# A change to a kernel

A Trainium2 kernel in raw Bass. Each change is traced through the code before it is run; then its result is given, and at the end why.

## The inputs

From the reference program:

~~~python
kernel_name = 'mk_gnn_resnorm_d1_gnn_r8_d41a4d'
_drawn_inputs = setup_inputs
def setup_inputs(seed: int=0):
    np.random.seed(seed)
    _w = jnp.asarray
    def _rec_inputs():
        import jax
        import jax.numpy as jnp
        _gk = jax.random.key(seed)
        x = -0.0001978 + 0.9998 * jax.random.normal(jax.random.fold_in(_gk, 1), (12500, 64), jnp.float32)
        _s = jax.random.randint(jax.random.fold_in(_gk, 2), (100000,), 0, 12500, jnp.int32)
        _d = jax.random.randint(jax.random.fold_in(_gk, 3), (100000,), 0, 12500, jnp.int32)
        _loop = jnp.arange(12500, dtype=jnp.int32)
        src = jnp.concatenate([_s, _d, _loop])
        dst = jnp.concatenate([_d, _s, _loop])
        _o = jnp.argsort(dst, stable=True)
        src = src[_o]
        dst = dst[_o]
        edge_attr_64 = 5.93493e-05 + 1.00006 * jax.random.normal(jax.random.fold_in(_gk, 11), (212500, 64), jnp.float32)
        return (x, src, dst, edge_attr_64)
    x, src, dst, edge_attr_64 = _rec_inputs()
    def _L0_gnn_setup():
        import jax, jax.numpy as jnp
        import numpy as np
        N = 12500
        E = 150000
        D = 64
        def leaky_relu(x, slope=0.2):
            return jnp.where(x >= 0, x, slope * x)
        key = jax.random.key(seed)
        ks = jax.random.split(key, 10)
        indices = jax.random.randint(ks[0], (2, E), 0, N, dtype=jnp.int64)
        features = jax.random.normal(ks[1], (N, D), dtype=jnp.float32)
        e_r = jax.random.normal(ks[2], (E, D), dtype=jnp.float32)
        s = 1.0 / np.sqrt(D)
        W1_w = jax.random.normal(ks[3], (D, D), dtype=jnp.float32) * s
        W1_b = jax.random.normal(ks[4], (D,), dtype=jnp.float32) * s
        W2_w = jax.random.normal(ks[5], (D, D), dtype=jnp.float32) * s
        W2_b = jax.random.normal(ks[6], (D,), dtype=jnp.float32) * s
        Watt_w = jax.random.normal(ks[7], (D, D), dtype=jnp.float32) * s
        Watt_b = jax.random.normal(ks[8], (D,), dtype=jnp.float32) * s
        return {'indices': indices, 'features': features, 'e_r': e_r, 'num_nodes': N, 'W1_w': W1_w, 'W1_b': W1_b, 'W2_w': W2_w, 'W2_b': W2_b, 'Watt_w': Watt_w, 'Watt_b': Watt_b}
    _L0_gnn_all = _L0_gnn_setup()
    _L0_gnn_in = {k: v for k, v in _L0_gnn_all.items() if k in ('W1_w', 'W1_b', 'W2_w', 'W2_b', 'Watt_w', 'Watt_b')}
    del _L0_gnn_all
    return {'x': x, 'src': src, 'dst': dst, 'edge_attr_64': edge_attr_64, 'L0_gnn_W1_w': _L0_gnn_in['W1_w'], 'L0_gnn_W1_b': _L0_gnn_in['W1_b'], 'L0_gnn_W2_w': _L0_gnn_in['W2_w'], 'L0_gnn_W2_b': _L0_gnn_in['W2_b'], 'L0_gnn_Watt_w': _L0_gnn_in['Watt_w'], 'L0_gnn_Watt_b': _L0_gnn_in['Watt_b']}
def setup_inputs(seed=0):
    import zlib
    import numpy as np
    out = dict(_drawn_inputs(seed))
    spreads = {}
    factors = {'L0_gnn_Watt_b': 4.767}
    for name, (base, spread) in spreads.items():
        noise = np.random.default_rng([zlib.crc32(name.encode()), seed]).standard_normal(out[name].shape)
        drawn = base * np.exp(spread * noise) if base else spread * noise
        out[name] = jnp.asarray(drawn.astype(out[name].dtype))
    for name, factor in factors.items():
        out[name] = (out[name] * factor).astype(out[name].dtype)
    return out
~~~

## The kernel

This version passes the check below. Parts that the changes do not touch are left out, as marked.

~~~python
from collections import namedtuple
from contextlib import ExitStack
import concourse.bass as bass
from concourse import mybir
ALU = mybir.AluOpType
ACT = mybir.ActivationFunctionType
AX = mybir.AxisListType
F32 = mybir.dt.float32
BF16 = mybir.dt.bfloat16
I32 = mybir.dt.int32
P = 128
TILES = 15
CHUNK = 4
BUFS = 4
SEARCH_ROW = 1700
STEP = 8
PIECES = 4
MASKED = float(2 ** 100)
FAR = MASKED
LOWEST = -3.0e38
SLOPE = 0.2
EPS_ALPHA = 1e-9
EPS_NORM = 1e-5
Block = namedtuple("Block", "n four two fours twos known")
def at_block(turn, k):
    return Block(turn * BUFS + k, k % BUFS, k % 2, turn + k // BUFS, turn * 2 + k // 2, isinstance(turn, int))
def gnn_layer(nc, x, src, dst, edge_attr, w1, b1, w2, b2, watt, batt, out):
    N, D = x.shape
    E, = src.shape
    BLOCKS = (N + P - 1) // P
    LAST = BLOCKS - 1
    LAST_NODES = N - LAST * P
    W = TILES * P
    WINDOWS = (E + W - 1) // W
    FINAL = WINDOWS - 1
    ROWS = E // SEARCH_ROW
    CHUNKS = [range(a, min(a + CHUNK, TILES)) for a in range(0, TILES, CHUNK)]
    NC = len(CHUNKS)
    PIECE_CHUNKS = [range(a, min(a + 2, NC)) for a in range(0, NC, 2)]
    NP = len(PIECE_CHUNKS)
    ROW = 2 * P
    STEPS = [range(a, min(a + STEP, BLOCKS)) for a in range(0, BLOCKS, STEP)]
    EARLY_STEPS = [(w, c) for w in range(2) for c in range(NC)]
    HEAD_STEPS = len(STEPS) + len(EARLY_STEPS)
    CHECK_STEP, FALLS_STEP, BRANCH_STEP = 5, 9, 10
    PIECE = STEP * (len(STEPS) // PIECES)
    TURNS = (FINAL - 2) // BUFS
    EARLY = LAST - 4
    DEVIATED = [(0, EARLY), (EARLY, LAST), (LAST, BLOCKS)]
    POOLED = [(0, EARLY // 2), (EARLY // 2, EARLY)]
    NORMED = [(EARLY, LAST), (LAST, BLOCKS)]
    SCALE = D ** -0.5
    LANES = ROWS
    STATE = D + 2
    assert BLOCKS * P + P >= N + LANES and (BLOCKS - (PIECES - 1) * PIECE) * STATE <= TILES * (2 * D + 1)
    assert D == 64 and ROWS * SEARCH_ROW == E and BLOCKS % 2 == 0 and TURNS * BUFS + 1 < FINAL
    assert (BLOCKS - (PIECES - 1) * PIECE) * D <= TILES * (2 * D + 1) and BUFS == PIECES
    assert BLOCKS <= P and ROWS <= P and W <= E and LAST_NODES > 0 and NP == 2
    with ExitStack() as ctx:
        def sb(name, shape, dt=F32):
            return ctx.enter_context(nc.sbuf_tensor(name, shape, dt))
        def bank(name, dt=F32):
            return ctx.enter_context(nc.psum_tensor(name, [P, 512 * 4 // mybir.dt.size(dt)], dt))
        def sem(name):
            return ctx.enter_context(nc.semaphore(name))
        def by_chunk(name):
            return [sem(f"{name}_{c}") for c in range(NC)]
        def by_piece(name):
            return [sem(f"{name}_{p}") for p in range(NP)]
        table = nc.dram_tensor("table", (N, 2 * D), F32, kind="Internal").ap()
        state = nc.dram_tensor("state", (BLOCKS * P + P, STATE), F32, kind="Internal").ap()
# ... lines 72 to 113 left out
        xw = [sb(f"xw{k}", [P, D]) for k in range(BUFS)]
# ... lines 115 to 144 left out
        z1 = sb("z1", [P, D])
# ... lines 146 to 158 left out
        def by_partition(t):
            return t[0:LAST * P, :].rearrange("(p b) d -> p b d", p=P)
        falling = hotT[0][:, :, :].rearrange("p g n -> p (g n)")[:, 0:SEARCH_ROW - 1]
        taken = [0]
        def part(width, dt=F32):
            taken[0] += width
            view = spare[0:LANES, taken[0] - width:taken[0]]
            return view if dt is F32 else view.bitcast(dt)
# ... lines 167 to 178 left out
        ps_acc = bank("ps_acc")
# ... lines 180 to 221 left out
        gathered = [[sem(f"gathered{k}_{c}") for c in range(NC)] for k in range(BUFS)]
        row_in = [sem(f"row_in{k}") for k in range(2)]
        h_in = [sem(f"h_in{k}") for k in range(2)]
        xw_in = [sem(f"xw_in{k}") for k in range(BUFS)]
# ... lines 226 to 248 left out
        summed = by_piece("summed")
        h_neigh_done = sem("h_neigh_done")
        sp_done = sem("sp_done")
        spT_ps = sem("spT_ps")
        spT_sb = sem("spT_sb")
        out_ps = sem("out_ps")
        y_done = sem("y_done")
        own = {name: sem(f"dve_{name}") for name in
               ("rel", "base", "score", "fwd", "bwd", "row", "gap", "first", "last",
                "sum", "den", "rden", "z1", "z2", "y", "bn", "aggr", "rstd", "own")}
        g_lower_set, g_fresh = scored[0], scored[1]
        g_in = edge_in[0], row_in[0], row_in[1]
        g_got = gathered[2][0:3]
        g_put = gathered[3][0]
        g_back = edge_in[1]
        g_added, g_tanh_done = added[0], tanh_done[0]
        g_wide, g_wide_ps = runs_done, rows_ps
        g_args, g_exps = arg_done, weights_done[0]
        g_sent_done, g_sums_ps, g_new_done = row_done, back_ps, hot_ps[0]
        g_own = own["rel"]
        std_ready = sem("std_ready")
        rstd_ready = sem("rstd_ready")
        centred = sem("centred")
        normed = sem("normed")
        pool_centred = sem("pool_centred")
        pool_normed = sem("pool_normed")
        stored = sem("stored")
        block = ctx.enter_context(nc.Block())
        def head_shape(s):
            if s < len(STEPS):
                return P, len(STEPS[s]) * D
            return D, len(CHUNKS[EARLY_STEPS[s - len(STEPS)][1]]) * P
        def pipeline(e, step):
            def turn(t, k):
                step(*(at_block(t, k + j) for j in (-3, -2, -1, 0, 1, 2)))
            for k in range(-1, BUFS):
                turn(0, k)
            with e.Fori(1, TURNS) as t:
                for k in range(BUFS):
                    turn(t, k)
            for k in range(TURNS * BUFS, WINDOWS + 3):
                turn(0, k)
        def exists(b):
            return not b.known or 0 <= b.n < WINDOWS
        def carried(b):
            return not b.known or 0 < b.n < FINAL
        def edge_at(b):
            return E - W if b.known and b.n == FINAL else b.n * W
        def follows(b, n):
            return not b.known or b.n >= n
        def cols(c):
            return CHUNKS[c][0], CHUNKS[c][-1] + 1
        def piece(p):
            return CHUNKS[PIECE_CHUNKS[p][0]][0], CHUNKS[PIECE_CHUNKS[p][-1]][-1] + 1
        def expanded(g):
            k = g % (2 * CHUNK)
            return ps_hd[g // (2 * CHUNK)][:, k * D:(k + 1) * D]
        def node_rows(t, b, a, z):
            return t[:, bass.ds(b.n, 1), a:z].rearrange("p a d -> p (a d)")
        def normalise(e, a, z, centred, normed, count):
            y = hx[:, a:z, 0:D]
            e.tensor_tensor(y, y, stats[:, a:z, 0:1].to_broadcast([P, z - a, D]), ALU.subtract).then_inc(centred, 1)
            e.wait_ge(centred, count)
            e.tensor_tensor(y, y, rstd[:, a:z].rearrange("p (b a) -> p b a", a=1).to_broadcast([P, z - a, D]),
                            ALU.mult).then_inc(normed, 1)
        def is_general(e):
            e.wait_ge(windows_ready, 1)
            return e.value_load(general_i[0:1, 0:1], min_val=0, max_val=2 * E) > 0
        def piece_blocks(e, body):
            for k in range(PIECES):
                a, z = k * PIECE, (k + 1) * PIECE if k < PIECES - 1 else BLOCKS
                with e.Fori(0, z - a) as i:
                    body(Block(i + a, 0, 0, 0, 0, False), k, i)
        @block.sync
        def _(sp):
            def load_x(k):
                a, z = k * PIECE, (k + 1) * PIECE if k < PIECES - 1 else LAST
                sp.dma_start(x_piece[k][:, 0:z - a, :], by_partition(x)[:, a:z, :]).then_inc(x_in[k], 16)
# ... lines 327 to 339 left out
            for tile, vector in ((b1_bc, b1), (b2_bc, b2)):
                sp.dma_start(tile[:, :], vector.rearrange("(a d) -> a d", a=1).to_broadcast([P, D]))\
                    .then_inc(bias_in, 16)
            def load_indices(b):
                o = edge_at(b)
                for tile, vector in ((src_i[b.four], src), (dst_i[b.four], dst)):
                    sp.dma_start(tile[:, :], vector[bass.ds(o, W)].rearrange("(p g) -> p g", g=TILES))\
                        .then_inc(index_in[b.four], 16)
            sp.wait_ge(old_set, 1)
            sp.dma_start(out[N - P:N, :], y_old[:, :]).then_inc(stored, 16)
# ... lines 350 to 356 left out
            def base_at(b):
                return sp.value_load(base_i[0:1, b.n:b.n + 1] if b.known else base_i[0:1, bass.ds(b.n, 1)],
                                     min_val=0, max_val=N - P)
            def load_edges(b):
                sp.dma_start(edge[b.two][:, :, :],
                             edge_attr[bass.ds(edge_at(b), W), :].rearrange("(p g) d -> p g d", g=TILES))\
                    .then_inc(edge_in[b.two], 16)
# ... lines 364 to 379 left out
            def load_h(b, n):
                sp.dma_start(hw[b.two][:, :], table[bass.ds(n, P), 0:D]).then_inc(h_in[b.two], 16)
            def load_nodes(b, n):
                sp.dma_start(xw[b.four][:, :], x[bass.ds(n, P), :]).then_inc(xw_in[b.four], 16)
            def store_nodes(b, n):
                sp.wait_ge(stored, 16 * (b.n + 1))
                sp.wait_ge(y_done, b.n + 1)
                sp.dma_start(out[bass.ds(n, P), :], y_out[b.two][:, :]).then_inc(stored, 16)
                if b.known and b.n == FINAL - 1:
                    sp.wait_ge(stored, 16 * (FINAL + 1))
                    sp.dma_start(y_old[:, :], out[N - P:N, :]).then_inc(old_in, 16)
            def step(third, before, prev, b, nxt, ahead):
                stores_at = base_at(third) if exists(third) else None
                nodes_at = base_at(b) if exists(b) else None
                h_at = base_at(ahead) if exists(ahead) and follows(ahead, 2) else None
                if exists(nxt):
                    if follows(nxt, 2):
                        sp.wait_ge(consts, 5)
                        sp.wait_ge(scored[NC - 1], nxt.n - 1)
                    load_edges(nxt)
                if exists(b):
                    if follows(b, 2):
                        sp.wait_ge(consts, 5)
                        sp.wait_ge(ids_set, b.n - 1)
                    load_row(b)
                    if follows(b, BUFS):
                        sp.wait_ge(consts, 5)
                        sp.wait_ge(y_done, b.n - (BUFS - 1))
                    load_nodes(b, nodes_at)
                if exists(ahead) and follows(ahead, 2):
                    sp.wait_ge(consts, 5)
                    sp.wait_ge(h_left_set, ahead.n - 1)
                    load_indices(ahead)
                    load_h(ahead, h_at)
                if exists(third):
                    store_nodes(third, stores_at)
            def general_tile(t):
                sp.wait_ge(g_put, (t + 1) * 16)
                sp.dma_start(g_edge, edge_attr.rearrange("(p c) d -> p c d", p=LANES)[:, bass.ds(t, 1), :]
                             .rearrange("p c d -> p (c d)")).then_inc(g_in[0], 16)
                for k, tile, vector in ((1, g_src, src), (2, g_dst, dst)):
                    sp.dma_start(tile, vector.rearrange("(p c) -> p c", p=LANES)[:, bass.ds(t, 1)],
                                 allow_slow_non_contiguous=True).then_inc(g_in[k], 16)
            with sp.If(is_general(sp)):
                with sp.Fori(0, E // LANES) as t:
                    general_tile(t)
                sp.wait_ge(g_put, (E // LANES + 1) * 16)
                for k in range(PIECES):
                    a, z = k * PIECE, (k + 1) * PIECE if k < PIECES - 1 else LAST
# ... lines 429 to 431 left out
                def store(a, z):
                    sp.dma_start(by_partition(out)[:, a:z, :], hx[:, a:z, 0:D])\
                        .then_inc(stored, 16)
# ... lines 435 to 443 left out
            with sp.Else():
                sp.wait_ge(table_out, 16 * (len(STEPS) + 1))
                for n in range(2):
                    load_h(at_block(0, n), base_at(at_block(0, n)))
                pipeline(sp, step)
                sp.wait_ge(stored, 16 * (WINDOWS + 1))
        @block.gpsimd
        def _(pool):
            pool.memset(watt2[:, :], 0.0).then_inc(consts, 1)
            pool.memset(x_piece[PIECES - 1][:, LAST - (PIECES - 1) * PIECE, :], 0.0).then_inc(consts, 1)
            pool.iota(number_i[:, :], pattern=[[0, 1]], base=0, channel_multiplier=1).then_inc(consts, 1)
            pool.memset(ident[:, :], 0.0).then_inc(consts, 1)
            pool.wait_ge(consts, 4)
            pool.affine_select(out=ident[:, :], in_=ident[:, :], compare_op=ALU.not_equal, fill=1.0,
                               base=0, pattern=[[-1, P]], channel_multiplier=1).then_inc(consts, 1)
            for b in (at_block(0, n) for n in range(2)):
                pool.wait_ge(index_in[b.four], 32)
                for c, tiles in enumerate(CHUNKS):
                    for g in tiles:
                        pool.indirect_dma_start(got[b.four][:, g, D:2 * D], None, x,
                                                bass.IndirectOffsetOnAxis(ap=src_i[b.four][:, g:g + 1], axis=0))\
                            .then_inc(gathered[b.four][c], 16)
            pool.wait_ge(consts, 5)
            def gather(third, before, prev, b, nxt, ahead):
                if not exists(b) or not follows(b, 2):
                    return
                freed, loaded = b.n - (BUFS - 1), (b.fours + 1) * 32
                if not b.known:
                    freed, loaded = pool.to_reg(freed), pool.to_reg(loaded)
                    pool.wait_ge(consts, 5)
                pool.wait_ge(index_in[b.four], loaded)
                for c, tiles in enumerate(CHUNKS):
                    if c % 2 == 0 and follows(b, BUFS):
                        pool.wait_ge(consts, 5)
                        pool.wait_ge(summed[c // 2], freed)
                    for g in tiles:
                        pool.indirect_dma_start(got[b.four][:, g, 0:2 * D], None, table,
                                                bass.IndirectOffsetOnAxis(ap=src_i[b.four][:, g:g + 1], axis=0))\
                            .then_inc(gathered[b.four][c], 16)
            def general_tile(t):
                def rows(k, tile, source, index):
                    pool.indirect_dma_start(tile, None, source, bass.IndirectOffsetOnAxis(ap=index, axis=0),
                                            bounds_check=source.shape[0] - 1, oob_is_err=True).then_inc(g_got[k], 16)
                loads, tiles = pool.to_reg((t + 1) * 16), pool.to_reg(t + 1)
                pool.wait_ge(consts, 5)
                pool.wait_ge(g_in[1], loads)
                pool.wait_ge(g_in[2], loads)
                rows(0, g_source, table, g_src)
                rows(1, g_target, table, g_dst)
                rows(2, g_old, state, g_dst)
                pool.wait_ge(consts, 5)
                pool.wait_ge(g_new_done, tiles)
                pool.indirect_dma_start(state, bass.IndirectOffsetOnAxis(ap=g_to, axis=0), g_new, None,
                                        bounds_check=state.shape[0] - 1, oob_is_err=True).then_inc(g_put, 16)
            with pool.If(is_general(pool)):
                pool.wait_ge(table_out, 16 * (len(STEPS) + 1))
# ... lines 500 to 505 left out
                pool.dma_start(state.rearrange("(p c) d -> p c d", p=P),
                               state_piece[0][:, 0:1, :].to_broadcast([P, BLOCKS + 1, STATE])).then_inc(g_put, 16)
                pool.wait_ge(g_put, 16)
                with pool.Fori(0, E // LANES) as t:
                    general_tile(t)
                pool.wait_ge(rstd_ready, 1)
                for k, (a, z) in enumerate(POOLED):
                    normalise(pool, a, z, pool_centred, pool_normed, k + 1)
            with pool.Else():
                pool.wait_ge(table_out, 16 * (len(STEPS) + 1))
                pipeline(pool, gather)
        @block.scalar
        def _(act):
            def load_indices(b):
                o = edge_at(b)
                for tile, vector in ((src_i[b.four], src), (dst_i[b.four], dst)):
                    act.dma_start(tile[:, :], vector[bass.ds(o, W)].rearrange("(p g) -> p g", g=TILES))\
                        .then_inc(index_in[b.four], 16)
            for n in range(2):
                load_indices(at_block(0, n))
            act.dma_start(batt_bc[:, :], batt.rearrange("(a d) -> a d", a=1).to_broadcast([P, D])).then_inc(batt_in, 16)
            act.dma_start(rows_i[0:ROWS, :], dst.rearrange("(r c) -> r c", r=ROWS)).then_inc(rows_in, 16)
            act.dma_start(next_first[0:ROWS - 1, :], dst.rearrange("(r c) -> r c", r=ROWS)[1:ROWS, 0:1],
                          allow_slow_non_contiguous=True).then_inc(next_in, 16)
            act.wait_ge(w_ps, 1)
            act.activation(watt2T[:, :], ps_misc[:, 0:P], ACT.Copy).then_inc(w_sb, 1)
            def copy_xT(s):
                p, n = head_shape(s)
                act.wait_ge(xT_ps, s + 1)
                if s >= 2:
                    act.wait_ge(h_ps, s - 1)
                act.activation(xT[s % 2][0:p, 0:n], ps_hd[s % 2][0:p, 0:n], ACT.Copy).then_inc(xT_sb, 1)
            def place_x(k):
                act.wait_ge(x_in[k], 16 if k < PIECES - 1 else 32)
                a, z = k * PIECE, (k + 1) * PIECE if k < PIECES - 1 else BLOCKS
                act.activation(hx[:, a:z, D:2 * D], x_piece[k][:, :, :], ACT.Copy).then_inc(x_set, 1)
            for s in range(HEAD_STEPS):
                copy_xT(s)
                if s % (PIECE // STEP) == 0 and s // (PIECE // STEP) < PIECES:
                    place_x(s // (PIECE // STEP))
            act.wait_ge(w_ps, 2)
            act.activation(w12T[:, :], ps_misc[:, 0:D], ACT.Copy).then_inc(w_sb, 1)
            def copy_hot(b, p):
                a, z = piece(p)
                act.wait_ge(hot_ps[p], b.n + 1)
                if follows(b, 2):
                    act.wait_ge(hd_ready[p], b.n - 1)
                ps = ps_hot[p][:, 0:(z - a) * P].rearrange("p (g e) -> p g e", e=P)
                if p == NP - 1:
                    if follows(b, BUFS):
                        act.wait_ge(carry_ps, b.n - (BUFS - 1))
                    act.activation(sel[b.four][:, :], ps[:, z - a - 1, P - 1:P], ACT.Copy, bias=1.0, scale=-1.0)
                act.activation(hotT[b.two][:, a:z, :], ps, ACT.Copy, bias=1.0, scale=-1.0).then_inc(hot_sb[p], 1)
            def split_h(b, part):
                if part == 0:
                    act.wait_ge(h_in[b.two], (b.twos + 1) * 16)
                    if follows(b, 2):
                        act.wait_ge(hd_ready[NP - 1], b.n - 1)
                    act.activation(h3[b.two][:, 0, :], hw[b.two][:, :], ACT.Copy, scale=SCALE).then_inc(h_high, 1)
                else:
                    act.wait_ge(h_left_set, b.n + 1)
                    act.activation(h3[b.two][:, 1, :], h_left[:, :], ACT.Copy).then_inc(h_mid, 1)
            def tanh(b, c):
                a, z = cols(c)
                act.wait_ge(added[c], b.n + 1)
                act.activation(edge[b.two][:, a:z, :], edge[b.two][:, a:z, :], ACT.Tanh).then_inc(tanh_done[c], 1)
            def set_ids(b):
                act.wait_ge(index_in[b.four], (b.fours + 1) * 32)
                if follows(b, 1):
                    act.wait_ge(arg_done, b.n)
                ids = dst_i[b.four][:, 0:TILES]
                act.activation(here[:, :], ids, ACT.Copy, scale=FAR)
                act.activation(away[:, :], ids, ACT.Copy, scale=-FAR).then_inc(here_set, 1)
                act.wait_ge(here_set, b.n + 1)
                act.activation(from_first[:, :], ids, ACT.Identity, bias=here[:, 0:1], scale=-FAR)
                act.activation(from_last[:, :], ids, ACT.Identity, bias=away[:, TILES - 1:TILES], scale=FAR)
                act.wait_ge(row_in[b.two], (b.twos + 1) * 32)
                act.activation(row_here[:, :], row_i[b.two][:, :], ACT.Copy, scale=FAR).then_inc(ids_set, 1)
            def weigh(b, p):
                if p == 0:
                    act.wait_ge(arg_done, b.n + 1)
                if follows(b, 1):
                    act.wait_ge(summed[p], b.n)
                if p == 0 and carried(b):
                    if follows(b, 2):
                        act.wait_ge(summed[NP - 1], b.n)
                    act.activation(carry_weight[:, :], carry_arg[:, :], ACT.Exp)
                for g in range(*piece(p)):
                    last = act.activation(weight[:, g, :], hot[b.four][:, g, :], ACT.Exp,
                                          bias=arg[:, g:g + 1], scale=-MASKED)
                last.then_inc(weights_done[p], 1)
            def copy_sum_prod(b):
                act.wait_ge(spT_ps, b.n + 1)
                act.activation(sum_prodT[:, :], m_spT, ACT.Copy).then_inc(spT_sb, 1)
            def deviation(b):
                act.wait_ge(own["aggr"], b.n + 1)
                act.activation(std1[:, :], mean_var[:, 1:2], ACT.Sqrt, bias=eps_col[:, 0:1]).then_inc(std_set, 1)
            def copy_carry(b):
                act.wait_ge(carry_ps, b.n + 1)
                act.activation(carry_row[:, :], m_carry, ACT.Copy).then_inc(carry_sb, 1)
            def deviations(k):
                a, z = DEVIATED[k]
                act.wait_ge(y_done, z)
                act.activation(std[:, a:z], stats[:, a:z, 1], ACT.Sqrt, bias=eps_col[:, 0:1]).then_inc(std_ready, 1)
            def step(third, before, prev, b, nxt, ahead):
                if exists(b):
                    tanh(b, 0)
                    tanh(b, 1)
                if exists(nxt):
                    split_h(nxt, 0)
                    copy_hot(nxt, 0)
                if exists(prev):
                    weigh(prev, 0)
                if exists(b):
                    tanh(b, 2)
                if exists(nxt):
                    split_h(nxt, 1)
                    copy_hot(nxt, 1)
                if exists(prev):
                    weigh(prev, 1)
                if exists(before):
                    copy_sum_prod(before)
                if exists(prev) and carried(prev):
                    copy_carry(before)
                if exists(third):
                    deviation(third)
                if exists(b):
                    tanh(b, 3)
                    set_ids(b)
            def general_tile(t):
                act.wait_ge(g_added, t + 1)
                act.activation(g_edge, g_edge, ACT.Tanh).then_inc(g_tanh_done, 1)
                act.wait_ge(g_args, t + 1)
                act.activation(g_prob, g_arg, ACT.Exp)
                act.activation(g_keep, g_fade, ACT.Exp).then_inc(g_exps, 1)
            with act.If(is_general(act)):
                with act.Fori(0, E // LANES) as t:
                    general_tile(t)
                piece_blocks(act, lambda b, k, i: copy_sum_prod(b))
# ... lines 645 to 649 left out
        def _(pe):
# ... lines 651 to 653 left out
            def transpose_x(s):
                if s % (PIECE // STEP) == 0 and s // (PIECE // STEP) < PIECES:
                    k = s // (PIECE // STEP)
                    pe.wait_ge(x_in[k], 16 if k < PIECES - 1 else 32)
# ... lines 658 to 666 left out
            def transpose_early(s):
                w, c = EARLY_STEPS[s - len(STEPS)]
                pe.wait_ge(gathered[w][c], 16 * len(CHUNKS[c]))
                pe.wait_ge(xT_sb, s - 1)
                for k, g in enumerate(CHUNKS[c]):
                    last = pe.transpose(ps_hd[s % 2][0:D, k * P:(k + 1) * P], got[w][:, g, D:2 * D], ident[:, :])
                last.then_inc(xT_ps, 1)
# ... lines 674 to 705 left out
            def transpose_hot(b, p):
                pe.wait_ge(hot_built[PIECE_CHUNKS[p][-1]], b.n + 1)
                if follows(b, 1):
                    pe.wait_ge(hot_sb[p], b.n)
                for g in range(*piece(p)):
                    k = g - piece(p)[0]
                    last = pe.transpose(ps_hot[p][:, k * P:(k + 1) * P],
                                        hot[b.four][:, g, :], ident16[:, :])
                last.then_inc(hot_ps[p], 1)
# ... lines 715 to 726 left out
            def lay_rows(b):
                pe.wait_ge(consts, 5)
                pe.wait_ge(runs_done, b.n + 1)
                if follows(b, 1):
                    pe.wait_ge(row_done, b.n)
                for k in range(2):
                    last = pe.transpose(ps_row[0:1, k:ROW:2], part_max[:, k * (TILES - 1):k * (TILES - 1) + 1],
                                        ident[:, :])
                last.then_inc(rows_ps, 1)
            def lay_back(b):
                pe.wait_ge(consts, 5)
                pe.wait_ge(row_done, b.n + 1)
                if follows(b, 1):
                    pe.wait_ge(arg_done, b.n)
                for k in range(2):
                    last = pe.transpose(m_back[:, k:k + 1], row_max[b.two][0:1, k:ROW:2], ident[0:1, 0:1])
                last.then_inc(back_ps, 1)
            def sum_edges(b, p):
                if p == 0:
                    if follows(b, 1):
                        pe.wait_ge(own["sum"], b.n)
                    if follows(b, 2):
                        pe.wait_ge(own["z1"], b.n - 1)
                pe.wait_ge(weights_done[p], b.n + 1)
                for g in range(*piece(p)):
                    if g == TILES - 1 and carried(b):
                        pe.wait_ge(consts, 5)
                        pe.wait_ge(carry_sb, b.n)
                        pe.matmul(a_sum[0:1, :], carry_weight[:, :], carry_row[:, :], start=False, stop=False)
                    last = pe.matmul(a_sum, weight[:, g, :], got[b.four][:, g, D:2 * D + 1],
                                     start=(g == 0), stop=(g == TILES - 1))
                last.then_inc(summed[p], 1)
            def take_carry(b):
                pe.wait_ge(own["sum"], b.n + 1)
                pe.matmul(m_carry, sel[b.four][:, :], sums[:, :], start=True, stop=True).then_inc(carry_ps, 1)
            def transpose_sum_prod(b):
                pe.wait_ge(sp_done, b.n + 1)
                pe.transpose(m_spT, sum_prod[:, :], ident[:, :]).then_inc(spT_ps, 1)
            def dense(b):
                pe.wait_ge(spT_sb, b.n + 1)
                pe.matmul(a_out, sum_prodT[:, :], w12T[:, :], start=True, stop=True).then_inc(out_ps, 1)
            pe.wait_ge(ones_set, BUFS)
            pe.wait_ge(w_sb, 2)
            pe.wait_ge(numbers_set, 1)
            pe.wait_ge(h_sb, HEAD_STEPS)
            pe.transpose(row_iota, numbers, ident16[:, :]).then_inc(iota_ps, 1)
            def step(third, before, prev, b, nxt, ahead):
                if exists(third):
                    dense(third)
                if exists(b):
                    expand(b, 0)
                if exists(prev):
                    lay_rows(prev)
# ... lines 780 to 786 left out
                if exists(prev):
                    sum_edges(prev, 0)
                if exists(before):
                    transpose_sum_prod(before)
                if exists(prev) and carried(prev):
                    take_carry(before)
                if exists(prev):
                    sum_edges(prev, 1)
            def general_tile(t):
                pe.wait_ge(g_wide, t + 1)
                pe.transpose(ps_hd[0][0:LANES, 0:LANES], g_dst_wide, ident[0:LANES, 0:LANES])
                pe.transpose(ps_hd[1][0:LANES, 0:LANES], g_score_wide, ident[0:LANES, 0:LANES])\
                    .then_inc(g_wide_ps, 1)
                pe.wait_ge(g_sent_done, t + 1)
                pe.matmul(ps_sc[0][0:LANES, 0:D + 1], g_same, g_sent, start=True, stop=True).then_inc(g_sums_ps, 1)
            def general_block(b, k, i):
                pe.matmul(a_sum, ident[:, :], state_piece[k][:, bass.ds(i, 1), 0:D + 1].rearrange("p a d -> p (a d)"),
                          start=True, stop=True).then_inc(summed[NP - 1], 1)
                transpose_sum_prod(b)
                dense(b)
                pe.wait_ge(own["z1"], b.n + 1)
            with pe.If(is_general(pe)):
                with pe.Fori(0, E // LANES) as t:
# ... lines 810 to 815 left out
        def _(dve):
            done = [0]
            def link(ins):
                done[0] += 1
                ins.then_inc(dve_c, 1)
                dve.wait_ge(dve_c, done[0])
# ... lines 822 to 864 left out
            def choose():
                dve.wait_ge(head_ps, 1)
                link(dve.tensor_tensor(general[:, :], over[:, :], a_falls, ALU.add))
                dve.tensor_copy(general_i[:, :], general[:, :])
                link(dve.tensor_copy(base_all[:, :], a_bases))
                link(dve.tensor_scalar(valid[:, :], number[:, :], float(N - P), base_all[:, WINDOWS:WINDOWS + 1],
                                       ALU.add, ALU.is_ge))
                dve.tensor_scalar(invalid[:, :], valid[:, :], -1.0, 1.0, ALU.mult, ALU.add).then_inc(windows_ready, 1)
            def step_h(s):
                a, z = STEPS[s][0], STEPS[s][-1] + 1
                dve.wait_ge(h_ps, s + 1)
                dve.tensor_tensor(hx[:, a:z, 0:D], ps_sc[s % 2][:, 0:(z - a) * D].rearrange("p (b d) -> p b d", d=D),
                                  batt_bc[:, :].rearrange("p (a d) -> p a d", a=1).to_broadcast([P, z - a, D]),
                                  ALU.add).then_inc(h_sb, 1)
            def step_early(s):
                w, c = EARLY_STEPS[s - len(STEPS)]
                a, z = cols(c)
                dve.wait_ge(h_ps, s + 1)
                dve.tensor_tensor(got[w][:, a:z, 0:D], ps_sc[s % 2][:, 0:(z - a) * D].rearrange("p (b d) -> p b d", d=D),
                                  batt_bc[:, :].rearrange("p (a d) -> p a d", a=1).to_broadcast([P, z - a, D]),
                                  ALU.add).then_inc(h_sb, 1)
# ... lines 886 to 901 left out
            def chain(name, ins, b):
                ins.then_inc(own[name], 1)
                dve.wait_ge(own[name], b.n + 1)
            def place(b):
                dve.wait_ge(index_in[b.four], (b.fours + 1) * 32)
                if follows(b, 1):
                    dve.wait_ge(hot_built[NC - 1], b.n)
                column = base_all[:, b.n:b.n + 1] if b.known else base_all[:, bass.ds(b.n, 1)]
                chain("base", dve.tensor_copy(base[:, :], column), b)
                chain("rel", dve.tensor_scalar(
                    dst_rel[:, :, :], dst_i[b.four][:, :].rearrange("p (g a) -> p g a", a=1).to_broadcast([P, TILES, 2]),
                    base[:, 0:1], None, ALU.subtract), b)
# ... lines 914 to 926 left out
            def build_hot(b, c):
                a, z = cols(c)
                if c == 0 and follows(b, BUFS):
                    dve.wait_ge(weights_done[NP - 1], b.n - (BUFS - 1))
                dve.tensor_tensor(
                    hot[b.four][:, a:z, :].rearrange("p g (n a) -> p g n a", a=2),
                    row_iota.rearrange("p (z n a) -> p z n a", z=1, a=2).to_broadcast([P, z - a, P // 2, 2]),
                    dst_rel[:, a:z, :].rearrange("p g (z a) -> p g z a", z=1).to_broadcast([P, z - a, P // 2, 2]),
                    ALU.not_equal).then_inc(hot_built[c], 1)
            def add(b, c):
                a, z = cols(c)
                if c == 0:
                    dve.wait_ge(edge_in[b.two], (b.twos + 1) * 16)
                dve.wait_ge(gathered[b.four][c], (b.fours + 1) * (16 * (z - a)))
                dve.tensor_tensor(edge[b.two][:, a:z, :], edge[b.two][:, a:z, :], got[b.four][:, a:z, 0:D],
                                  ALU.add).then_inc(added[c], 1)
            def dot(b, c):
                a, z = cols(c)
                dve.wait_ge(consts, 5)
                dve.wait_ge(tanh_done[c], b.n + 1)
                dve.wait_ge(hd_ready[c // 2], b.n + 1)
                for k, g in enumerate(CHUNKS[c]):
                    last = dve.tensor_tensor_reduce(
                        out=edge[b.two][:, g, :], in0=edge[b.two][:, g, :],
                        in1=expanded(g), scale=1.0, scalar=0.0,
                        op0=ALU.mult, op1=ALU.add, accum_out=raw[b.two][:, g:g + 1])
                last.then_inc(scored[c], 1)
            def finish_scores(b):
                dve.wait_ge(scored[NC - 1], b.n + 1)
                chain("score", dve.scalar_tensor_tensor(out=score[:, :], in0=raw[b.two][:, :], scalar=SLOPE,
                                                        in1=raw[b.two][:, :], op0=ALU.mult, op1=ALU.max), b)
# ... lines 958 to 962 left out
            def scan_row(b):
                dve.wait_ge(rows_ps, b.n + 1)
                initial = row_max[1 - b.two][:, ROW - 1:ROW] if carried(b) else LOWEST
                chain("row", dve.tensor_tensor_scan(ps_row[0:1, 0:ROW], row_gap[:, 0:ROW], ps_row[0:1, 0:ROW], initial,
                                                    ALU.add, ALU.max), b)
                dve.tensor_tensor_scan(row_max[b.two][:, ROW - 1::-1], row_gap[:, ROW:0:-1], ps_row[0:1, ROW - 1::-1],
                                       LOWEST, ALU.add, ALU.max).then_inc(row_done, 1)
            def exponents(b):
                dve.wait_ge(back_ps, b.n + 1)
                chain("first", dve.scalar_tensor_tensor(out=first_max[:, :], in0=from_first[:, :], scalar=m_back[:, 0:1],
                                                        in1=part_max[:, :], op0=ALU.add, op1=ALU.max), b)
                chain("last", dve.scalar_tensor_tensor(out=edge_max[:, :], in0=from_last[:, :], scalar=m_back[:, 1:2],
                                                       in1=first_max[:, :], op0=ALU.add, op1=ALU.max), b)
                if carried(b):
                    dve.scalar_tensor_tensor(out=carry_arg[:, :], in0=row_max[1 - b.two][:, ROW - 1:ROW],
                                             scalar=row_gap[:, 0:1], in1=row_max[b.two][:, 0:1],
                                             op0=ALU.add, op1=ALU.subtract)
                dve.tensor_tensor(arg[:, 0:TILES], score[:, 0:TILES], edge_max[:, :], ALU.subtract).then_inc(arg_done, 1)
            def set_gaps(b):
                dve.wait_ge(ids_set, b.n + 1)
                dve.wait_ge(arg_done, b.n)
                dve.tensor_tensor(gap[:, 1:TILES], here[:, 0:TILES - 1], here[:, 1:TILES], ALU.subtract)
                chain("gap", dve.tensor_tensor(row_gap[:, 0:ROW], row_here[:, 0:ROW], row_here[:, 1:ROW + 1],
                                               ALU.subtract), b)
            def neighbours(b, xb):
                dve.wait_ge(summed[NP - 1], b.n + 1)
                chain("sum", dve.tensor_copy(sums[:, :], a_sum), b)
                chain("den", dve.tensor_scalar(den[:, :], sums[:, D:D + 1], EPS_ALPHA, None, ALU.add), b)
                chain("rden", dve.reciprocal(rden[:, :], den[:, :]), b)
                dve.tensor_scalar(h_neigh[:, :], sums[:, 0:D], rden[:, 0:1], None, ALU.mult)\
                    .then_inc(h_neigh_done, 1)
                dve.wait_ge(h_neigh_done, b.n + 1)
                dve.tensor_tensor(sum_prod[:, 0:D], h_neigh[:, :], xb, ALU.add)
                dve.tensor_tensor(sum_prod[:, D:2 * D], h_neigh[:, :], xb, ALU.mult).then_inc(sp_done, 1)
            def activated(b):
                dve.wait_ge(own["z1"], b.n + 1)
                chain("z2", dve.scalar_tensor_tensor(out=z2[:, :], in0=z1[:, :], scalar=SLOPE, in1=z1[:, :],
                                                     op0=ALU.mult, op1=ALU.max), b)
            def add_bias(b):
                dve.wait_ge(out_ps, b.n + 1)
                dve.tensor_tensor(z1[:, :], a_out, b12[:, :], ALU.add).then_inc(own["z1"], 1)
            def moments(b):
                dve.bn_stats(bn6[:, :], y_new[:, :]).then_inc(own["bn"], 1)
                dve.wait_ge(consts, 5)
                dve.wait_ge(own["bn"], b.n + 1)
                chain("aggr", dve.bn_aggr(mean_var[:, :], bn6[:, :]), b)
            def finish_nodes(b):
                activated(b)
                chain("y", dve.tensor_tensor(y_new[:, :], xw[b.four][:, :], z2[:, :], ALU.add), b)
                moments(b)
            def normalise_nodes(b):
                dve.wait_ge(std_set, b.n + 1)
                chain("rstd", dve.reciprocal(rstd1[:, :], std1[:, :]), b)
                if b.known and b.n == FINAL:
                    chain("own", dve.tensor_scalar(y_own[:, :], y_new[:, :], mean_var[:, 0:1], rstd1[:, 0:1],
                                                   ALU.subtract, ALU.mult), Block(0, 0, 0, 0, 0, True))
                    chain("own", dve.tensor_scalar(y_own[:, :], y_own[:, :], valid[:, 0:1], None, ALU.mult),
                          Block(1, 0, 0, 0, 0, True))
                    dve.wait_ge(old_in, 16)
                    dve.scalar_tensor_tensor(out=y_out[b.two][:, :], in0=y_old[:, :], scalar=invalid[:, 0:1],
                                             in1=y_own[:, :], op0=ALU.mult, op1=ALU.add).then_inc(y_done, 1)
                    return
                if follows(b, 2):
                    dve.wait_ge(consts, 5)
                    dve.wait_ge(stored, 16 * b.n)
                dve.tensor_scalar(y_out[b.two][:, :], y_new[:, :], mean_var[:, 0:1], rstd1[:, 0:1],
                                  ALU.subtract, ALU.mult).then_inc(y_done, 1)
            def invert(k):
                a, z = DEVIATED[k]
                dve.wait_ge(std_ready, k + 1)
                dve.reciprocal(rstd[:, a:z], std[:, a:z]).then_inc(rstd_ready, 1)
            def normalise_part(k):
                invert(k + 1)
                dve.wait_ge(rstd_ready, k + 2)
                normalise(dve, *NORMED[k], centred, normed, k + 1)
            def step(third, before, prev, b, nxt, ahead):
# ... lines 1039 to 1044 left out
                if exists(nxt):
                    place(nxt)
                    build_hot(nxt, 0)
                    build_hot(nxt, 1)
                if exists(b):
                    add(b, 1)
                    dot(b, 0)
                if exists(nxt):
                    build_hot(nxt, 2)
                    build_hot(nxt, 3)
                if exists(prev):
                    exponents(prev)
                if exists(third):
                    add_bias(third)
                if exists(nxt):
                    split_h(nxt, 0)
                if exists(third):
                    finish_nodes(third)
                if exists(b):
                    add(b, 2)
                    dot(b, 1)
                if exists(before):
                    dve.wait_ge(xw_in[before.four], (before.fours + 1) * 16)
                    neighbours(before, xw[before.four][:, :])
                if exists(nxt):
                    split_h(nxt, 1)
                if exists(b):
                    add(b, 3)
                    dot(b, 2)
                if exists(third):
                    normalise_nodes(third)
                if exists(b):
                    dot(b, 3)
                    set_gaps(b)
            LINKS = 19
            def general_tile(t):
                links = [0]
                def own_next(ins):
                    links[0] += 1
                    ins.then_inc(g_own, 1)
                    dve.wait_ge(g_own, t * LINKS + links[0])
                dve.wait_ge(g_in[2], (t + 1) * 16)
                own_next(dve.tensor_copy(g_dst_f, g_dst))
                own_next(dve.tensor_copy(g_dst_wide, g_dst_f.to_broadcast([LANES, LANES])))
                dve.wait_ge(g_in[0], (t + 1) * 16)
                for k in range(3):
                    dve.wait_ge(g_got[k], (t + 1) * 16)
                dve.tensor_tensor(g_edge, g_edge, g_source[:, 0:D], ALU.add).then_inc(g_added, 1)
                dve.wait_ge(g_tanh_done, t + 1)
                own_next(dve.tensor_tensor(g_edge, g_edge, g_target[:, 0:D], ALU.mult))
                own_next(dve.tensor_reduce(g_raw, g_edge, AX.X, ALU.add))
                own_next(dve.tensor_scalar(g_scaled, g_raw, SCALE, None, ALU.mult))
                own_next(dve.scalar_tensor_tensor(out=g_score, in0=g_scaled, scalar=SLOPE, in1=g_scaled,
                                                  op0=ALU.mult, op1=ALU.max))
                dve.tensor_copy(g_score_wide, g_score.to_broadcast([LANES, LANES])).then_inc(g_wide, 1)
                dve.wait_ge(g_wide_ps, t + 1)
                own_next(dve.tensor_scalar(g_same, ps_hd[0][0:LANES, 0:LANES], g_dst_f, None, ALU.is_equal))
                own_next(dve.tensor_scalar(g_far, ps_hd[0][0:LANES, 0:LANES], g_dst_f, -MASKED,
                                           ALU.not_equal, ALU.mult))
                own_next(dve.tensor_tensor(g_far, g_far, ps_hd[1][0:LANES, 0:LANES], ALU.add))
                own_next(dve.tensor_reduce(g_most, g_far, AX.X, ALU.max))
                own_next(dve.tensor_tensor(g_new[:, D + 1:D + 2], g_most, g_old[:, D + 1:D + 2], ALU.max))
                own_next(dve.tensor_tensor(g_arg, g_score, g_new[:, D + 1:D + 2], ALU.subtract))
                dve.tensor_tensor(g_fade, g_old[:, D + 1:D + 2], g_new[:, D + 1:D + 2], ALU.subtract)\
                    .then_inc(g_args, 1)
                own_next(dve.tensor_tensor(g_before, g_same, g_lower, ALU.mult))
                own_next(dve.tensor_reduce(g_earlier, g_before, AX.X, ALU.max))
                own_next(dve.tensor_tensor(g_rise, g_slot, g_dst_f, ALU.subtract))
                own_next(dve.tensor_tensor(g_move, g_rise, g_earlier, ALU.mult))
                own_next(dve.tensor_tensor(g_scaled, g_dst_f, g_move, ALU.add))
                own_next(dve.tensor_copy(g_to, g_scaled))
                dve.wait_ge(g_exps, t + 1)
                dve.tensor_copy(g_sent[:, D:D + 1], g_prob)
                dve.tensor_scalar(g_sent[:, 0:D], g_source[:, D:2 * D], g_prob, None, ALU.mult)\
                    .then_inc(g_sent_done, 1)
                own_next(dve.tensor_scalar(g_new[:, 0:D + 1], g_old[:, 0:D + 1], g_keep, None, ALU.mult))
                dve.wait_ge(g_sums_ps, t + 1)
                dve.tensor_tensor(g_new[:, 0:D + 1], g_new[:, 0:D + 1], ps_sc[0][0:LANES, 0:D + 1], ALU.add)\
                    .then_inc(g_new_done, 1)
                assert links[0] == LINKS, links
            def general_block(b, k, i):
                neighbours(b, node_rows(hx, b, D, 2 * D))
                add_bias(b)
                activated(b)
                chain("y", dve.tensor_tensor(y_new[:, :], node_rows(hx, b, D, 2 * D), z2[:, :], ALU.add), b)
                dve.tensor_copy(node_rows(hx, b, 0, D), y_new[:, :])
                moments(b)
                dve.tensor_copy(node_rows(stats, b, 0, 2), mean_var[:, :]).then_inc(y_done, 1)
# ... lines 1133 to 1145 left out
_INS = ['x', 'src', 'dst', 'edge_attr_64', 'L0_gnn_W1_w', 'L0_gnn_W1_b', 'L0_gnn_W2_w', 'L0_gnn_W2_b',
        'L0_gnn_Watt_w', 'L0_gnn_Watt_b']
def kernel(**inputs):
# ... lines 1149 to 1153 left out
    for name in _INS:
        a = _np.ascontiguousarray(inputs[name])
        arrays[f"in_{name}"] = a
        args.append(nc.dram_tensor(f"in_{name}", a.shape, mybir.dt.from_np(a.dtype), kind="ExternalInput").ap())
    args.append(nc.dram_tensor("out_0", arrays["in_x"].shape, F32, kind="ExternalOutput").ap())
# ... lines 1159 to 1162 left out
~~~

## The check

Each version is built for the chip and then run in the instruction-level simulator with its race detector on. The run must end, and the outputs must be finite and agree with the reference within bounds. A version can fail by a data race, a semaphore race, a deadlock, NaN or inf, wrong values, a read of memory that it has not written, or a refusal by the build. The simulator fills memory that was never written with NaN and refuses most reads of bytes that still belong to an earlier tile.

## Change 1, to the kernel above

~~~diff
--- before.py
+++ after.py
@@ -12,6 +12,7 @@
 TILES = 15
 CHUNK = 4
 BUFS = 4
+FIRST = 3
 SEARCH_ROW = 1700
 STEP = 8
 PIECES = 4
@@ -40,7 +41,7 @@
     NP = len(PIECE_CHUNKS)
     ROW = 2 * P
     STEPS = [range(a, min(a + STEP, BLOCKS)) for a in range(0, BLOCKS, STEP)]
-    EARLY_STEPS = [(w, c) for w in range(2) for c in range(NC)]
+    EARLY_STEPS = [(w, c) for w in range(FIRST) for c in range(NC)]
     HEAD_STEPS = len(STEPS) + len(EARLY_STEPS)
     CHECK_STEP, FALLS_STEP, BRANCH_STEP = 5, 9, 10
     PIECE = STEP * (len(STEPS) // PIECES)
@@ -258,8 +259,8 @@
                 "sum", "den", "rden", "z1", "z2", "y", "bn", "aggr", "rstd", "own")}
         g_lower_set, g_fresh = scored[0], scored[1]
         g_in = edge_in[0], row_in[0], row_in[1]
-        g_got = gathered[2][0:3]
-        g_put = gathered[3][0]
+        g_got = gathered[3][0:3]
+        g_put = gathered[3][3]
         g_back = edge_in[1]
         g_added, g_tanh_done = added[0], tanh_done[0]
         g_wide, g_wide_ps = runs_done, rows_ps
@@ -294,6 +295,8 @@
             return not b.known or 0 < b.n < FINAL
         def edge_at(b):
             return E - W if b.known and b.n == FINAL else b.n * W
+        def final(b):
+            return b.known and b.n == FINAL
         def follows(b, n):
             return not b.known or b.n >= n
         def cols(c):
@@ -409,7 +412,8 @@
                 if exists(ahead) and follows(ahead, 2):
                     sp.wait_ge(consts, 5)
                     sp.wait_ge(h_left_set, ahead.n - 1)
-                    load_indices(ahead)
+                    if follows(ahead, FIRST):
+                        load_indices(ahead)
                     load_h(ahead, h_at)
                 if exists(third):
                     store_nodes(third, stores_at)
@@ -456,7 +460,7 @@
             pool.wait_ge(consts, 4)
             pool.affine_select(out=ident[:, :], in_=ident[:, :], compare_op=ALU.not_equal, fill=1.0,
                                base=0, pattern=[[-1, P]], channel_multiplier=1).then_inc(consts, 1)
-            for b in (at_block(0, n) for n in range(2)):
+            for b in (at_block(0, n) for n in range(FIRST)):
                 pool.wait_ge(index_in[b.four], 32)
                 for c, tiles in enumerate(CHUNKS):
                     for g in tiles:
@@ -465,7 +469,7 @@
                             .then_inc(gathered[b.four][c], 16)
             pool.wait_ge(consts, 5)
             def gather(third, before, prev, b, nxt, ahead):
-                if not exists(b) or not follows(b, 2):
+                if not exists(b) or not follows(b, FIRST):
                     return
                 freed, loaded = b.n - (BUFS - 1), (b.fours + 1) * 32
                 if not b.known:
@@ -521,7 +525,7 @@
                 for tile, vector in ((src_i[b.four], src), (dst_i[b.four], dst)):
                     act.dma_start(tile[:, :], vector[bass.ds(o, W)].rearrange("(p g) -> p g", g=TILES))\
                         .then_inc(index_in[b.four], 16)
-            for n in range(2):
+            for n in range(FIRST):
                 load_indices(at_block(0, n))
             act.dma_start(batt_bc[:, :], batt.rearrange("(a d) -> a d", a=1).to_broadcast([P, D])).then_inc(batt_in, 16)
             act.dma_start(rows_i[0:ROWS, :], dst.rearrange("(r c) -> r c", r=ROWS)).then_inc(rows_in, 16)
@@ -623,13 +627,16 @@
                     copy_hot(nxt, 1)
                 if exists(prev):
                     weigh(prev, 1)
+                if final(b):
+                    set_ids(b)
+                    tanh(b, 3)
                 if exists(before):
                     copy_sum_prod(before)
                 if exists(prev) and carried(prev):
                     copy_carry(before)
                 if exists(third):
                     deviation(third)
-                if exists(b):
+                if exists(b) and not final(b):
                     tanh(b, 3)
                     set_ids(b)
             def general_tile(t):
@@ -1054,6 +1061,10 @@
                     build_hot(nxt, 3)
                 if exists(prev):
                     exponents(prev)
+                if final(before):
+                    dve.wait_ge(out_ps, third.n + 1)
+                    dve.wait_ge(xw_in[before.four], (before.fours + 1) * 16)
+                    neighbours(before, xw[before.four][:, :])
                 if exists(third):
                     add_bias(third)
                 if exists(nxt):
@@ -1063,7 +1074,7 @@
                 if exists(b):
                     add(b, 2)
                     dot(b, 1)
-                if exists(before):
+                if exists(before) and not final(before):
                     dve.wait_ge(xw_in[before.four], (before.fours + 1) * 16)
                     neighbours(before, xw[before.four][:, :])
                 if exists(nxt):
@@ -1071,11 +1082,13 @@
                 if exists(b):
                     add(b, 3)
                     dot(b, 2)
-                if exists(third):
+                if exists(third) and not final(b):
                     normalise_nodes(third)
                 if exists(b):
                     dot(b, 3)
                     set_gaps(b)
+                if exists(third) and final(b):
+                    normalise_nodes(third)
             LINKS = 19
             def general_tile(t):
                 links = [0]
~~~

### Trace

**Step 1. Hunks in order.**
- `FIRST = 3` and `EARLY_STEPS ... range(FIRST)`: 12 early steps instead of 8, so window 2 is projected in the head. Touches `got[2]`, `gathered[2]`, `ps_hd`, `xT`, `ps_sc`, `HEAD_STEPS`.
- `g_got`, `g_put`: general-path semaphores move to `gathered[3][0:3]` and `gathered[3][3]`.
- `final(b)`: new predicate.
- sync `step`: `load_indices(ahead)` only from window 3.
- gpsimd: raw `x` gathers for windows 0..2; `gather` skips window 2.
- scalar: indices of three windows loaded first. For b = FINAL, `set_ids` then `tanh(b, 3)` move ahead of `copy_sum_prod`, `copy_carry` and `deviation`.
- vector: for before = FINAL, `neighbours` moves ahead of `add_bias(third)`, with `dve.wait_ge(out_ps, third.n + 1)`. For b = FINAL, `normalise_nodes(third)` moves to the end.

**Step 2. Constants.** E = 212500 and W = 1920 give WINDOWS = 111, FINAL = 110. BLOCKS = 98, STEPS has 13 entries, so HEAD_STEPS goes from 21 to 25. NC = 4 with chunk lengths 4, 4, 4, 3. TURNS = 27, and the traced loop covers b = 4..107. Everything at 108..113 is unrolled with `known` true, so `final` is decided when building.

**Step 3. Are the index loads of window 2 counted once?** `load_indices(at_block(0, 2))` on the scalar queue gives `index_in[2]` = 32. At k = 0 the sync engine has ahead = 2 and skips it. Window 6 is loaded by sync after `h_left_set` ≥ 5 and brings 64; readers ask for `(b.fours + 1) * 32` = 64. Counts agree.

**Step 4. Does window 2 fill `got[2]` consistently?** Early gathers write columns D:2D and raise `gathered[2][c]` by 64, 64, 64, 48. `transpose_early` waits `16 * len(CHUNKS[c])`, and `step_early` writes columns 0:D. Later `add(2, c)` waits `(b.fours + 1) * (16 * (z - a))`, the same value. Window 6 asks for twice that, supplied by its own gathers after `summed` ≥ 3. The vector engine's wait between its `step_early` writes and its `add` reads lies in omitted lines. Whether `x_piece` shares bytes with `got[2]` is also defined in omitted lines, so nothing is concluded from it.

**Step 5. General-path semaphores.** Early gathers now use `gathered[2]`, so leaving `g_got` there would have started at 64. `gathered[3]` receives nothing before the branch, and `gather` for window 3 runs only in the other branch. `g_put` at `gathered[3][3]` is distinct from the three of `g_got`. This closes.

**Step 6. Scalar order at b = 110: can it deadlock?** prev = 109, before = 108, third = 107.
- `set_ids(110)` waits `arg_done` ≥ 110, already awaited by `weigh(109, 0)`, and `row_in[0]`. Sync's `load_row(110)` needs `ids_set` ≥ 109, set two windows earlier; sync's prior store needs `y_done` ≥ 107, from the preceding vector step.
- `tanh(110, 3)` waits `added[3]` ≥ 111. Vector reaches `add(110, 3)` after `neighbours(108)`, which needs `summed[1]` ≥ 109. That came from the tensor engine's previous step, with `carry_sb` ≥ 108 from the scalar engine's previous step.
- `sum_edges(109, 1)` needs `carry_sb` ≥ 109 from `copy_carry(108)`, now behind `tanh(110, 3)`. No printed vector line before `add(110, 3)` needs `summed[1]` ≥ 110.

No cycle appears. The new `set_ids` position overwrites `here`, `from_first` and `from_last` only after `exponents(109)` raised `arg_done`.

**Step 7. `normalise_nodes(107)` moved behind `set_gaps(110)`.** It waits `std_set` ≥ 108, from `deviation(107)`, after `tanh(110, 3)`. `set_gaps(110)` needs `ids_set` ≥ 111, issued earlier on the scalar engine. `y_new` and `mean_var` are next written by `finish_nodes(108)` in the following vector step, after the reads. `y_done` still counts in order. It closes.

**Step 8. `neighbours(110)` ahead of `add_bias(109)`: incoming hazards.** This is the step with b = 112, before = 110, third = 109. `neighbours(110)` reads `a_sum` and overwrites `sums` and `sum_prod`. Is `sum_prod` of 109 still being transposed? The new wait `out_ps` ≥ 110 means `dense(109)` completed, hence `transpose_sum_prod(109)` and its copy too. The same wait puts the `a_out` write of `dense(109)` before the read of `a_sum`, should both lie in one bank. `sums` has no `take_carry(109)` reader, since `carried` is false at 110. `xw_in[2]` is awaited. These incoming edges close.

**Step 9. The outgoing edge: who keeps `dense(110)` off `a_out` until `add_bias(109)` has read it?** The reader is `dve.tensor_tensor(z1[:, :], a_out, b12[:, :], ALU.add).then_inc(own["z1"], 1)`. The next writer is `pe.matmul(a_out, sum_prodT[:, :], w12T[:, :], start=True, stop=True)` for window 110, and its only wait is `pe.wait_ge(spT_sb, b.n + 1)`, that is 111. Both name the same unindexed `a_out`.

In the old order, vector ran `add_bias(109)` and then `neighbours(110)`. `sp_done` = 111 therefore came after the read (`finish_nodes(109)` waits `own["z1"]` ≥ 110 in between). The transpose, the scalar copy and `dense(110)` all followed it.

In the new order, `sp_done` = 111 is raised by `neighbours(110)` before `add_bias(109)` is issued. From there `transpose_sum_prod(110)` runs, `copy_sum_prod(110)` raises `spT_sb` to 111, and `dense(110)` may write. None of these waits for `own["z1"]` ≥ 110.

**Step 10. Could another wait supply the edge?**
- Tensor engine: the last `own["z1"]` wait is in `sum_edges(110, 0)`, `b.n - 1` = 109, covering `add_bias(108)` only. At steps 112 and 113 prev does not exist, so no later `sum_edges` runs.
- Scalar engine: `deviation(109)` waits `own["aggr"]` ≥ 110, which follows the read, but the step issues `copy_sum_prod(before)` ahead of `deviation(third)`. `spT_sb` can reach 111 first.
- `general_block` holds `pe.wait_ge(own["z1"], b.n + 1)` after `dense`; at steps 112 and 113 the pipelined branch has no counterpart.

The omitted tensor lines 780 to 786 lie between `lay_rows(prev)` and `sum_edges(prev, 0)`. Neither window exists at 112 or 113, and the printed `dense` opens step 113. The read and the write stay unordered. The Trainium skill's overview states that engines run in parallel and synchronise only through semaphores, so an early vector issue proves nothing. Its PSUM page adds that a tensor write and a vector read in one bank and quadrant are not arbitrated and must be guarded.

**Step 11. Weighing.** Semaphore counts, the early window and the moved scalar work hold on the printed lines. The missing edge is in the code on every schedule: `add_bias(109)` reads `a_out` in PSUM while `dense(110)` may write it. On likely timing the read still comes first, so values would probably be right, and a detector that saw only actual overlap might stay silent. One that follows semaphores should report it. The forecast is a data race on `a_out` near the end of the pipelined branch.

Verdict before the run: it fails with a data race (chance of passing: 14 in 100).

### Result

The version failed with a data race.

~~~text
PsumBankConflict: PSUM bank conflict (core 0): PE WRITE(ps_acc) and the earlier DVE READ(ps_acc) both use PSUM bank 5, partitions 0-31, and nothing orders them: the earlier instruction is DVE instruction #7374 and engine PE is only synchronized with DVE instructions through #7373.
Prior Instruction I-5591 : DVE TensorTensor wait:S[out_ps]>=110 out=[dt.float32@z1_set:[[64, 128], [1, 64]]] in=[dt.float32@ps_acc_set+256:[[512, 128], [1, 64]], dt.float32@b12_set:[[64, 128], [1, 64]]] op=AluOpType.add  update:S[dve_z1]++1
Current Instruction I-3936 :  PE Matmult wait:S[spT_sb]>=111 out=[dt.float32@ps_acc_set+256:[[512, 128], [1, 64]]] in=[dt.float32@w12T_set:[[64, 128], [1, 64]], dt.float32@sum_prodT_set:[[128, 128], [1, 128]]] start_tensor_calc=True stop_tensor_calc=True tile_size=(128, 128) tile_position=(0, 0)  update:S[out_ps]++1
~~~

## Trying a fix

Step 9 found this fault. I-5591 is `add_bias(109)`, waiting `out_ps` >= 110; I-3936 is `dense(110)`, waiting only `spT_sb` >= 111 before writing `ps_acc`. The tensor engine needs `own["z1"]` >= 110 at that last dense; all earlier windows keep the old vector order.

~~~diff
--- before.py
+++ after.py
@@ -771,4 +771,6 @@
                 pe.transpose(m_spT, sum_prod[:, :], ident[:, :]).then_inc(spT_ps, 1)
             def dense(b):
+                if final(b):
+                    pe.wait_ge(own["z1"], b.n)
                 pe.wait_ge(spT_sb, b.n + 1)
                 pe.matmul(a_out, sum_prodT[:, :], w12T[:, :], start=True, stop=True).then_inc(out_ps, 1)
~~~

`dense(110)` now waits for the increment of `add_bias(109)`, so the read ends before the write. That read needs only `dense(109)`, so no cycle arises; the increment of `add_bias(110)` needs `dense(110)` and follows the wait. The general path passes blocks with `known` false and is unchanged. A second fault in omitted lines, hidden by the first stop, remains the main risk, though the printed edges close. Chance of passing: 85 in 100.

The patched version passed the check.

The run confirms that the wait removes the reported conflict; the patched version was not run on a chip. It cures the fault, giving up only overlap of `dense(110)` with `add_bias(109)`. The same wait in `transpose_sum_prod` would also order it. "That read needs only `dense(109)`" is false: `neighbours(110)`, with its `summed` wait, precedes it. The tensor engine issues `sum_edges(110, 1)`, which meets that wait, before `dense(110)`, so there is still no cycle. "All earlier windows keep the old vector order" holds for `neighbours` against `add_bias` only: change 1 also moved `normalise_nodes(107)`. That the tensor engine's general path passes `known` false rests on omitted lines.

## Why change 1 failed

A TensorE write and a VectorE read of one bank × quadrant must be ordered: the message reports that nothing orders them, and the Trainium skill's PSUM page asks for a semaphore guard. In the passing kernel `add_bias(third)` and `finish_nodes(third)` preceded `neighbours(before, ...)`, so `sp_done` carried that order. A run on a chip could be harmed by an overlap, with a collision error and wrong data; likely timing puts the read first (not run).

The trace in hindsight. The forecast was right, on the right pair. Step 9 decided it, with step 10 ruling out `own["z1"]` through `sum_edges` and `own["aggr"]` through `deviation`. Step 11's doubt whether the checker would follow semaphores is settled: it reported a missing order although the read came earlier in that run. For step 8's "should both lie in one bank", the message places `a_out` in `ps_acc` at +256; where `a_sum` lies is in omitted lines, so that condition stays open. Step 4 left `got[2]` against `x_piece` and the vector wait to omitted lines; the patched version's pass found no fault there in the simulator. Step 10 also passed over omitted lines, arguing that prev is absent.

To carry over. When a consumer's chain is moved ahead of another read on the same engine, check whether the semaphore it raises had also carried the release of that read's operand to the next writer. A wait added for the moved block's inputs does not by itself protect the operand of the read that it overtakes.
